# A change to a kernel

A Trainium2 kernel in raw Bass. Each change is traced through the code before it is run; then its result is given, and at the end why.

## The inputs

From the reference program:

~~~python
kernel_name = 'mk_gps_d1_gnn_r8_d5b3b2'
~~~

The reference program's inputs, by name, type and shape:

~~~text
x: float32 [1250, 512]
src: int32 [21250]
dst: int32 [21250]
L0_gnn_W1: float32 [512, 512]
L0_gnn_b1: float32 [512]
L0_gnn_W2: float32 [512, 512]
L0_gnn_b2: float32 [512]
L0_mix_w: float32 [256, 512]
L0_mix_Wkqv: float32 [512, 1536]
L0_mix_bkqv: float32 [1536]
L0_mix_Wo: float32 [512, 512]
L0_mix_bo: float32 [512]
L0_mix_W1: float32 [512, 512]
L0_mix_b1: float32 [512]
L0_mix_W2: float32 [512, 512]
L0_mix_b2: float32 [512]
L0_mix_g1: float32 [512]
L0_mix_be1: float32 [512]
L0_mix_g2: float32 [512]
L0_mix_be2: float32 [512]
L0_ffn_router_w: float32 [512, 8]
L0_ffn_router_b: float32 [8]
L0_ffn_gate_up_proj: float32 [8, 512, 2048]
L0_ffn_gate_up_proj_bias: float32 [8, 2048]
L0_ffn_down_proj: float32 [8, 1024, 512]
L0_ffn_down_proj_bias: float32 [8, 512]
~~~

## The kernel

This version passes the check below. Parts that the changes do not touch are left out, as marked.

~~~python
from contextlib import ExitStack
import concourse.bass as bass
from concourse import mybir
ALU = mybir.AluOpType
ACT = mybir.ActivationFunctionType
AX_X = mybir.AxisListType.X
F32 = mybir.dt.float32
F32R = mybir.dt.float32r
BF16 = mybir.dt.bfloat16
I32 = mybir.dt.int32
U32 = mybir.dt.uint32
I16 = mybir.dt.int16
P = 128
BANK = 512
EPS = 1e-5
ATT_EPS = 1e-8
def bass_gps_gnn_performer_moe(nc, x, src, dst, gw1, gb1, gw2, gb2, w, wkqv, bkqv, wo, bo, w1, b1, w2, b2,
                               g1, be1, g2, be2, rw, rb, wgu, bgu, wd, bd, out):
    N, D = x.shape
    E = src.shape[0]
    M = w.shape[0]
    NX = rw.shape[1]
    I = wd.shape[1]
    TOP = 2
    NT = -(-N // P)
    KD = D // P
    KM = M // P
    KI = I // P
    LAST = N - (NT - 1) * P
    ET = -(-E // P)
    EFULL = E // P
    EREST = E - EFULL * P
    NOWHERE = 2047
    SLOTS = (TOP * N + NX * (P - 1)) // P
    SLOTS_MIN = -(-TOP * N // P)
    RING = 4
    assert D == BANK and EREST and ET + RING - 1 <= 2 * P and M % P == 0
    def rows(t):
        return P if t < NT - 1 else LAST
    COLS = [(a, min(BANK, N - a)) for a in range(0, N, BANK)]
    NC = len(COLS)
    TPC = BANK // P
    a_n = 0
    def a_stage(n):
        nonlocal a_n
        a_n += n
        return a_n - n
    A_VEC = a_stage(1)
    A_WT = a_stage(KM)
    A_XMT = a_stage(KD * NC)
    A_Z = a_stage(KD * NC)
    A_R = a_stage(KD * NC)
    A_KQ = a_stage(2 * KD * NC)
    A_KP = a_stage(NT)
    A_QP = a_stage(NT)
    A_QPT = a_stage(KM * NC)
    A_KPTV = a_stage(KM)
    A_ATT = a_stage(KD * NC)
    A_H = a_stage(KD * NC)
    A_G = a_stage(KD * NC)
    A_X2T = a_stage(NT)
    A_END = a_n
    D_EDGE, D_RANGE, D_XDK, D_V = 0, 1, 2, 3
    D_XDQ = D_V + NT
    D_KSUM = D_XDQ + 1
    D_Y = D_KSUM + 1
# ... lines 67 to 71 left out
            d_last += 1
        if t >= 2:
            D_LOG[t - 2] = d_last
            d_last += 1
    D_RANK = d_last
    D_SLOT = D_RANK + 1
    with ExitStack() as ctx:
        def sb(name, shape, dt=F32):
            return ctx.enter_context(nc.sbuf_tensor(name, shape, dt))
        def sem(name):
            return ctx.enter_context(nc.semaphore(name))
        xr = sb("x_rows", [P, NT, D])
        r1 = sb("r1", [P, NT * D])
        HALF = 2 * KD * N + NT * M
        assert NT * N <= HALF
        B2, B4 = HALF, HALF + KD * N
        B5 = B4 + 2 * NT * M
        arena_at = nc.sbuf_base
        arena = sb("arena", [P, B5 + NT * D])
        CW = KD * BANK
        GC, DC = 2 * I // BANK, KI // KD
        assert D == BANK and KD * BANK == CW and 2 * (GC + DC) * CW + 2 * I + 2 * D <= B5 + NT * D
        w_sp = nc.alloc_sbuf_tensor_at("weights_split", [P, GC + DC, 2, CW], F32R, offset=arena_at)
        aT_sp = nc.alloc_sbuf_tensor_at("act_split", [P, 2, I], F32R, offset=arena_at + 8 * (GC + DC) * CW)
        xT_sp = nc.alloc_sbuf_tensor_at("rows_split", [P, 2, D], F32R, offset=arena_at + 8 * (GC + DC) * CW + 8 * I)
        wa = sb("weights", [P, 5 * KD * D + KD * M + 3 * D + 4 * P])
        def t3(ap, n):
            return ap.rearrange("p (a b) -> p a b", a=n)
        xn = t3(r1[:, :], NT)
        v = xn
        cT = t3(arena[:, 0:NT * N], NT)
        kT = t3(arena[:, 0:KD * N], KD)
        qT = t3(arena[:, KD * N:2 * KD * N], KD)
        kp = t3(arena[:, 2 * KD * N:HALF], NT)
        kptvT = t3(arena[:, 0:KM * D], KM)
        yhat = t3(arena[:, 0:NT * D], NT)
        w_raw = t3(arena[:, 0:KM * D], KM)
        o = KM * D
        e_int = arena[:, o:o + 4 * P].bitcast(I32).rearrange("p (a g c) -> p a g c", a=2, g=2)
        o += 4 * P
        e_f = arena[:, o:o + 4 * P].rearrange("p (a g c) -> p a g c", a=2, g=2)
        o += 4 * P
        e_diag = arena[:, o:o + 4 * P].rearrange("p (a g c) -> p a g c", a=2, g=2)
        xmT = t3(arena[:, B2:B2 + KD * N], KD)
        attT = xmT
        zero = arena[:, B2:B2 + D]
        gT = xmT
        zT = t3(arena[:, B4:B4 + KD * N], KD)
        sq = zT
        hT = zT
        RW = NT * P + P
        ring = t3(arena[:, B4:B4 + RING * RW // 2].bitcast(BF16), RING)
        c_stage = arena[:, B4 + RING * RW // 2:B4 + RING * RW // 2 + N]
        assert RING * RW // 2 + N <= 2 * NT * M
        qp = t3(arena[:, B4:B4 + NT * M], NT)
        qpT = t3(arena[:, B4 + NT * M:B4 + NT * M + KM * N], KM)
        x2 = t3(arena[:, B4:B4 + 2 * D], 2)
        x2T = arena[:, B4 + 2 * D:B4 + 4 * D].rearrange("p (b k c) -> p b k c", b=2, k=KD)
        xm = t3(arena[:, B5:B5 + NT * D], NT)
        rT = t3(arena[:, B5:B5 + KD * N], KD)
        WSZ = KD * D
        gw1_s = t3(wa[:, 0:WSZ], KD)
        ksum, kpsum, qk = (wa[:, i * M:(i + 1) * M] for i in range(3))
        gw2_s = t3(wa[:, WSZ:2 * WSZ], KD)
        EW = N + (NT - 1) * P
        e_id = wa[:, WSZ:WSZ + EW // 2].bitcast(BF16)
        o = WSZ + EW // 2 + 1
        iota16 = wa[:, o:o + NT * P // 2].bitcast(I16)
        assert o + NT * P // 2 <= 2 * WSZ
        kqv_s = t3(wa[:, 2 * WSZ:5 * WSZ], KD)
        wo_s, w1_s, w2_s = (t3(wa[:, (2 + i) * WSZ:(3 + i) * WSZ], KD) for i in range(3))
# ... lines 143 to 145 left out
        BIAS_STEP = WSZ + KD * M
# ... lines 147 to 158 left out
        V_G1, V_BE1, V_G2, V_BE2, V_GB1, V_B1, V_BK, V_BQ = (KD * i for i in range(8))
# ... lines 160 to 170 left out
        sd = sb("sd", [P, NT])
        rstd = sb("rstd", [P, NT])
        rstd2 = sb("rstd2", [P, NT])
        nmr = sb("nmr", [P, NT])
        mm2 = sb("minmax", [P, 4])
        xdn = sb("xdn", [P, 2 * NT])
        den = sb("den", [P, NT])
        rden = sb("rden", [P, NT])
        piota = sb("piota", [P, 1])
        lo_j = sb("lo_j", [P, 1])
        hi_j = sb("hi_j", [P, 1])
        rng = sb("rng", [P, 4])
        rng_i = sb("rng_i", [P, 3], I32)
        place_i = sb("place_i", [P, SLOTS], I32)
        used_i = sb("used_i", [P, NX], I32)
        used_end_i = sb("used_end_i", [P, NX + 1], I32)
        last_i = sb("last_i", [P, 2], I32)
        change_i = sb("change_i", [P, SLOTS], I32)
        pos_i = sb("pos_i", [P, TOP, NT], I32)
        idx_i = sb("idx_i", [P, SLOTS], I32)
        idx_s = sb("idx_s", [P, 1], I32)
        wgt = sb("wgt", [P, TOP, NT])
        logit = sb("logit", [P, NT, NX])
        erow = t3(arena[:, B5:B5 + 5 * 2 * P], 5)
        o = 2 * D
        def r1_take(n):
            nonlocal o
            o += n
            assert o <= NT * D
            return r1[:, o - n:o]
# ... lines 201 to 203 left out
        KT = TOP * NT
# ... lines 205 to 232 left out
        CB = 4
        yg = arena[:, 0:CB * TOP * D].rearrange("p (b k c) -> p b k c", b=CB, k=TOP)
        ob = t3(arena[:, CB * TOP * D:CB * (TOP + 1) * D], CB)
        ps = ctx.enter_context(nc.psum_tensor("ps", [P, 8, BANK], F32))
        x2_d = nc.dram_tensor("x2_scratch", (N, D), F32, kind="Internal").ap()
        y_d = nc.dram_tensor("y_scratch", (SLOTS * P, D), F32, kind="Internal").ap()
# ... lines 239 to 241 left out
        pads = sem("edge_pads")
        dch = sem("dve_chain")
        pch = sem("pool_chain")
        sq_in, sq_out = sem("sqrt_in"), sem("sqrt_out")
        a_in, a_out = sem("act_tile_full"), sem("act_tile_out")
        d_in, d_out = sem("dve_tile_full"), sem("dve_tile_out")
        range_ready = sem("edge_ranges_ready")
        oh_ready, oh_free = sem("onehots_ready"), sem("onehots_free")
        c_full, c_out = sem("counts_full"), sem("counts_out")
        ct_full, ct_out = sem("countsT_full"), sem("countsT_out")
        sq_ready, ks_ready = sem("squares_ready"), sem("keys_sum_ready")
        nmr_ready, xn_ready = sem("nmr_ready"), sem("xn_ready")
        xm_ready, yh_ready = sem("xm_ready"), sem("yhat_ready")
        xy_ready = sem("x_plus_y_ready")
        xn2_ready = sem("xn2_ready")
        st_x2 = [sem(f"x2_stored{i}") for i in range(2)]
        y_ready = sem("y_rows_ready")
        msk_ready, slot_ready, route_ready, exp_in, exp_out = (sem(n) for n in (
            "mask_ready", "slot_onehots_ready", "route_ready", "gate_exp_in", "gate_exp_out"))
        zero_ready, st_zero = sem("zeros_ready"), sem("zeros_stored")
        gu_raw = [sem(f"gate_up_chunk_loaded{i}") for i in range(2)]
        d_raw = [sem(f"down_chunk_loaded{i}") for i in range(DC)]
        b_ld = sem("biases_loaded")
        gu_hi, gu_split, d_hi, d_split = (sem(n) for n in (
            "gate_up_leading", "gate_up_split", "down_leading", "down_split"))
# ... lines 267 to 277 left out
        def tiled(ap):
            return ap.rearrange("(k p) n -> p k n", p=P)
        def one_row(ap):
            return ap.rearrange("(a n) -> a n", a=1)
        @block.sync
        def _(sp):
# ... lines 284 to 290 left out
            sp.dma_start(xr[:, 0:NT - 1, :], tiled(x[0:(NT - 1) * P, :])).then_inc(ld_x, 16)
            sp.dma_start(xr[0:LAST, NT - 1, :], x[(NT - 1) * P:N, :]).then_inc(ld_x, 16)
            sp.dma_start(w_raw, tiled(w)).then_inc(ld_w, 16)
            sp.wait_ge(zero_ready, 1)
            for s in range(SLOTS_MIN, SLOTS):
                sp.dma_start(y_d[s * P:(s + 1) * P, :], zero).then_inc(st_zero, 16)
            for at, vec in ((V_G1, g1), (V_BE1, be1), (V_G2, g2), (V_BE2, be2), (V_GB1, gb1), (V_B1, b1),
                            (V_BK, bkqv[0:2 * D])):
# ... lines 299 to 302 left out
            for to, row in ((bv_b, bkqv[2 * D:3 * D]), (bo_b, bo), (b2_b, b2), (gb2_b, gb2), (rb_b, rb)):
                sp.dma_start(to[:, :], row.partition_broadcast(P)).then_inc(ld_rows, 16)
            sp.dma_start(rw_s[:, :, :], tiled(rw)).then_inc(ld_rows, 16)
            sp.wait_ge(ct_out, NT * (NC + 1))
            sp.dma_start(gw2_s, tiled(gw2)).then_inc(ld_gw2, 16)
            sp.wait_ge(d_in, D_V + NT)
            for to, f in ((wo_s, wo), (w1_s, w1), (w2_s, w2)):
                sp.dma_start(to, tiled(f)).then_inc(ld_ow1w2, 16)
            def load_gate_up(e, c):
                w_e = wgu[bass.ds(e, 1), :, c * BANK:(c + 1) * BANK] if not isinstance(e, int) else \
                    wgu[e:e + 1, :, c * BANK:(c + 1) * BANK]
                sp.dma_start(t3(raw_gu[c % 2], KD), w_e.rearrange("a (k p) n -> p (a k) n", p=P))\
                    .then_inc(gu_raw[c % 2], 16)
            def load_down(e, h):
                w_e = wd[bass.ds(e, 1), h * CW // KD:(h + 1) * CW // KD, :] if not isinstance(e, int) else \
                    wd[e:e + 1, h * CW // KD:(h + 1) * CW // KD, :]
                sp.dma_start(t3(raw_d[h], KD), w_e.rearrange("a (k p) n -> p (a k) n", p=P)).then_inc(d_raw[h], 16)
# ... lines 320 to 368 left out
        def _(pool):
            n_link = 0
            def link(ins):
                nonlocal n_link
                n_link += 1
                ins.then_inc(pch, 1)
                pool.wait_ge(pch, n_link)
            link(nc.gpsimd.memset(ident[:, :], 0.0))
            nc.gpsimd.affine_select(out=ident[:, :], in_=ident[:, :], compare_op=ALU.not_equal, fill=1.0, base=0,
                                    pattern=[[-1, P]], channel_multiplier=1).then_inc(consts, 1)
            link(nc.gpsimd.memset(ones[:, :], 1.0))
            nc.gpsimd.memset(zero, 0.0).then_inc(zero_ready, 1)
            link(nc.gpsimd.memset(ident_b[:, :], 0.0))
            link(nc.gpsimd.affine_select(out=ident_b[:, :], in_=ident_b[:, :], compare_op=ALU.not_equal, fill=1.0,
                                         base=0, pattern=[[-1, P]], channel_multiplier=1))
            link(nc.gpsimd.iota(piota[:, :], pattern=[[0, 1]], base=0, channel_multiplier=1,
                                allow_small_or_imprecise_dtypes=True))
            nc.gpsimd.iota(iota16[:, :], pattern=[[1, NT * P]], base=0, channel_multiplier=0,
                           allow_small_or_imprecise_dtypes=True).then_inc(consts, 1)
            nc.gpsimd.iota(erow[:, 4, 0:ET], pattern=[[1, ET]], base=0, channel_multiplier=0,
                           allow_small_or_imprecise_dtypes=True).then_inc(consts, 1)
            link(nc.gpsimd.memset(e_id[:, :], 0.0))
            nc.gpsimd.affine_select(out=e_id[:, (NT - 1) * P:NT * P], in_=e_id[:, (NT - 1) * P:NT * P],
                                    compare_op=ALU.not_equal, fill=1.0, base=0, pattern=[[-1, P]],
                                    channel_multiplier=1).then_inc(consts, 1)
            link(nc.gpsimd.memset(ones_b[:, :], 1.0))
            nc.gpsimd.affine_select(out=tri_b[:, :], in_=ones_b[:, :], compare_op=ALU.is_gt, fill=0.0, base=0,
                                    pattern=[[1, P]], channel_multiplier=-1).then_inc(consts, 1)
            pool.wait_ge(ld_rows, 6 * 16)
            link(nc.gpsimd.tensor_tensor(b2_b[:, :], b2_b[:, :], gb2_b[:, :], ALU.add))
            for t in range(NT):
                pool.wait_ge(y_ready, t + 1)
                r = rows(t)
                link(nc.gpsimd.tensor_tensor(xr[0:r, t, :], xr[0:r, t, :], v[0:r, t, :], ALU.add))
                nc.gpsimd.tensor_tensor(xr[0:r, t, :], xr[0:r, t, :], b2_b[0:r, :], ALU.add).then_inc(xy_ready, 1)
            pool.wait_ge(xy_ready, NT)
            nc.gpsimd.iota(iota1[:, :], pattern=[[1, NX]], base=1, channel_multiplier=0,
                           allow_small_or_imprecise_dtypes=True).then_inc(consts, 1)
            nc.gpsimd.iota(iota_s[:, :], pattern=[[1, SLOTS]], base=0, channel_multiplier=0,
                           allow_small_or_imprecise_dtypes=True).then_inc(consts, 1)
            nc.gpsimd.iota(t3(tile_no, TOP), pattern=[[0, TOP], [1, NT]], base=0, channel_multiplier=0,
# ... lines 410 to 414 left out
            for c in range(GC):
                pool.wait_ge(gu_hi, c + 1)
                nc.gpsimd.tensor_tensor(w_sp[:, c, 1, :], raw_gu[c % 2], w_sp[:, c, 0, :].bitcast(F32), ALU.subtract)\
                    .then_inc(gu_split, 1)
            for h in range(DC):
                pool.wait_ge(d_hi, h + 1)
                nc.gpsimd.tensor_tensor(w_sp[:, GC + h, 1, :], raw_d[h], w_sp[:, GC + h, 0, :].bitcast(F32),
                                        ALU.subtract).then_inc(d_split, 1)
            pool.wait_ge(route_ready, 1)
            for i in range(2):
                pool.wait_ge(st_x2[i], 16 * (NT // 2))
            last = nc.gpsimd.value_load(last_i[0:1, 1:2], min_val=SLOTS_MIN - 1, max_val=SLOTS - 1)
            pool.sem_inc(xt_full, 1)
            with pool.Fori(0, last + 1) as s:
                pool.wait_ge(xt_full, s + 1)
                nc.gpsimd.tensor_copy(idx_s[:, :], idx_i[:, bass.ds(s, 1)]).then_inc(idx_ready, 1)
                pool.wait_ge(idx_ready, s + 1)
                pool.sem_inc(pool_passed, 1)
                nc.gpsimd.indirect_dma_start(xs, None, x2_d, bass.IndirectOffsetOnAxis(ap=idx_s[:, :], axis=0),
                                             bounds_check=N - 1).then_inc(gath, 16)
                pool.wait_ge(gath, (s + 1) * 16)
            pool.wait_ge(y_st, nc.gpsimd.snap((last + 3) * 16))
            pool.sem_inc(pool_passed, 1)
            for t in range(NT):
                r = rows(t)
                if t >= CB:
                    pool.wait_ge(o_ready, t - CB + 1)
                for k in range(TOP):
                    nc.gpsimd.indirect_dma_start(yg[0:r, t % CB, k, :], None, y_d,
                                                 bass.IndirectOffsetOnAxis(ap=pos_i[0:r, k, t:t + 1], axis=0),
                                                 bounds_check=SLOTS * P - 1).then_inc(cg[t % CB], 16)
        @block.scalar
        def _(act):
            n_sqrt = 0
            def sqrt(a, b):
                nonlocal n_sqrt
                n_sqrt += 1
                act.wait_ge(sq_in, n_sqrt)
                nc.scalar.activation(sd[:, a:b], ve[:, a:b], ACT.Sqrt).then_inc(sq_out, 1)
            def full(n):
                act.wait_ge(a_in, n + 1)
                return ps[:, n % 4, :]
            def linear(to, n0, cols, fn, bias):
                for b in range(KD):
                    for c, (a, m) in enumerate(cols):
                        bank = full(n0 + b * NC + c)
                        nc.scalar.activation(to[:, b, a:a + m], bank[:, 0:m], fn,
                                             bias=vT[:, bias + b:bias + b + 1]).then_inc(a_out, 1)
            nc.scalar.copy(vT[:, :], full(A_VEC)[:, 0:8 * KD]).then_inc(a_out, 1)
            for m in range(KM):
                nc.scalar.copy(wT[:, :, m * P:(m + 1) * P],
                               full(A_WT + m)[:, :].rearrange("p (k c) -> p k c", k=KD)).then_inc(a_out, 1)
            act.wait_ge(a_out, A_VEC + 1)
            def affine(to, n0, scale, bias):
                for b in range(KD):
                    for c, (a, m) in enumerate(COLS):
                        bank = full(n0 + b * NC + c)
                        nc.scalar.activation(to[:, b, a:a + m], bank[:, 0:m], ACT.Identity,
                                             scale=vT[:, scale + b:scale + b + 1],
                                             bias=vT[:, bias + b:bias + b + 1]).then_inc(a_out, 1)
            for j in range(NT + 1):
                if j < NT:
                    act.wait_ge(c_full, j + 1)
                    if j:
                        act.wait_ge(ct_full, NC * j)
                    for c, (a, m) in enumerate(COLS):
                        nc.scalar.copy(c_stage[:, a:a + m], ps[:, 3 * (j % 2) + c, 0:m]).then_inc(c_out, 1)
                if j == 0:
                    sqrt(0, NT)
                    sqrt(0, NT)
                    for t in range(NT):
                        r = rows(t)
                        if t == 0:
                            act.wait_ge(nmr_ready, 1)
                        nc.scalar.activation(xn[0:r, t, :], xr[0:r, t, :], ACT.Identity, scale=rstd[0:r, t:t + 1],
                                             bias=nmr[0:r, t:t + 1]).then_inc(xn_ready, 1)
                if j == 1:
                    act.wait_ge(xn_ready, NT)
                    act.wait_ge(nmr_ready, 2)
                    for t in range(NT):
                        r = rows(t)
                        nc.scalar.activation(xm[0:r, t, :], xn[0:r, t, :], ACT.Copy,
                                             scale=rstd2[0:r, t:t + 1]).then_inc(xm_ready, 1)
                if j < NT:
                    for g in range(NC):
                        n = NC * j + g
                        act.wait_ge(ct_full, n + 1)
                        bank = ps[:, 6 + n % 2, :].rearrange("p (k c) -> p k c", k=TPC)
                        r = rows(j)
                        whole = min(TPC, NT - 1 - TPC * g)
                        nc.scalar.copy(cT[:, TPC * g:TPC * g + whole, j * P:j * P + r], bank[:, 0:whole, 0:r])\
                            .then_inc(ct_out, 1)
                        if whole < TPC:
                            nc.scalar.copy(cT[0:LAST, NT - 1, j * P:j * P + r], bank[0:LAST, whole, 0:r])\
                                .then_inc(ct_out, 1)
            act.wait_ge(st_zero, 16 * (SLOTS - SLOTS_MIN))
            affine(xmT, A_XMT, V_G1, V_BE1)
            for b in range(KD):
                for c, (a, m) in enumerate(COLS):
                    nc.scalar.copy(zT[:, b, a:a + m], full(A_Z + b * NC + c)[:, 0:m]).then_inc(a_out, 1)
            linear(rT, A_R, COLS, ACT.Relu, V_GB1)
            linear(kT, A_KQ, COLS, ACT.Identity, V_BK)
            linear(qT, A_KQ + KD * NC, COLS, ACT.Identity, V_BQ)
            for i, (to, n0, d0) in enumerate(((kp, A_KP, D_XDK), (qp, A_QP, D_XDQ))):
                act.wait_ge(d_out, d0 + 1)
                for t in range(NT):
                    r = rows(t)
                    nc.scalar.activation(to[0:r, t, :], full(n0 + t)[0:r, 0:M], ACT.Exp,
                                         bias=xdn[0:r, i * NT + t:i * NT + t + 1]).then_inc(a_out, 1)
            for b in range(KM):
                for c, (a, m) in enumerate(COLS):
                    nc.scalar.copy(qpT[:, b, a:a + m], full(A_QPT + b * NC + c)[:, 0:m]).then_inc(a_out, 1)
            for b in range(KM):
                nc.scalar.copy(kptvT[:, b, :], full(A_KPTV + b)).then_inc(a_out, 1)
            for b in range(KD):
                for c, (a, m) in enumerate(COLS):
                    nc.scalar.copy(attT[:, b, a:a + m], full(A_ATT + b * NC + c)[:, 0:m]).then_inc(a_out, 1)
            for c in range(NC):
                sqrt(TPC * c, min(TPC * c + TPC, NT))
            affine(hT, A_H, V_G2, V_BE2)
            linear(gT, A_G, COLS, ACT.Gelu, V_B1)
            def gate_up_hi(i, c):
                act.wait_ge(gu_raw[c % 2], i * 32 + 16 * (c // 2 + 1))
                nc.scalar.copy(w_sp[:, c, 0, :], raw_gu[c % 2]).then_inc(gu_hi, 1)
            def down_hi(i, h):
                act.wait_ge(d_raw[h], i * 16 + 16)
                nc.scalar.copy(w_sp[:, GC + h, 0, :], raw_d[h]).then_inc(d_hi, 1)
            gate_up_hi(0, 0)
            gate_up_hi(0, 1)
            for t in range(NT + 1):
# ... lines 545 to 548 left out
                if t >= 1:
                    r = rows(t - 1)
                    nc.scalar.copy(x2T[:, (t - 1) % 2, :, 0:r],
                                   full(A_X2T + t - 1)[:, :].rearrange("p (k c) -> p k c", k=KD)[:, :, 0:r])\
                        .then_inc(a_out, 1)
            act.wait_ge(exp_in, 1)
            nc.scalar.activation(ex2[:, 1, :], ex2[:, 0, :], ACT.Exp).then_inc(exp_out, 1)
# ... lines 556 to 561 left out
            def xsT_out(s):
                act.wait_ge(xt_full, s + 2)
                if not (isinstance(s, int) and s == 0):
                    act.wait_ge(gu_full, s * GC)
                nc.scalar.copy(xT_sp[:, 0, :], ps[:, 7, :]).then_inc(xt_hi, 1)
            def slot(s, prev, nxt):
                if nxt:
# ... lines 569 to 588 left out
            def change_down(s):
                changed = nc.scalar.value_load(change_i[0:1, bass.ds(s - 1, 1)], min_val=0, max_val=1)
                i = nc.scalar.snap(nc.scalar.value_load(place_i[0:1, bass.ds(s, 1)], min_val=0, max_val=NX - 1))
                with act.If(changed):
                    act.wait_ge(dn_full, s)
                    for h in range(DC):
                        down_hi(i, h)
            def aT_out(n):
                for h in range(2):
                    act.wait_ge(at_full, 2 * n + h)
                    nc.scalar.copy(aT_sp[:, 0, h * BANK:(h + 1) * BANK], ps[:, 4 + h, :]).then_inc(at_hi, 1)
            def store(n):
                act.wait_ge(slot_done, n + 1)
                act.wait_ge(y_st, 16 * (n + 1))
                act.dma_start(y_d[bass.ds((n - 1) * P, P), :], ybuf[:, (n - 1) % 2, :]).then_inc(y_st, 16)
# ... lines 604 to 620 left out
        def _(dve):
            n_link = 0
            def link(ins):
                nonlocal n_link
                n_link += 1
                ins.then_inc(dch, 1)
                dve.wait_ge(dch, n_link)
            def full(n):
                dve.wait_ge(d_in, n + 1)
                return ps[:, 4 + n % 4, :]
            n_sqrt = 0
            def stats(t, rows_of):
                r = rows(t)
                link(nc.vector.bn_stats(st6[0:r, t, :], rows_of[0:r, t, :]))
                link(nc.vector.bn_aggr(mv[0:r, t, :], st6[0:r, t, :]))
            def rstds(a, b):
                nonlocal n_sqrt
                n_sqrt += 1
                nc.vector.tensor_scalar(ve[:, a:b], mv[:, a:b, 1], EPS, None, ALU.add).then_inc(sq_in, 1)
                dve.wait_ge(sq_out, n_sqrt)
                link(nc.vector.reciprocal(rstd[:, a:b], sd[:, a:b]))
            def normed(to, rows_of, t):
                r = rows(t)
                return nc.vector.tensor_scalar(to, rows_of[0:r, t, :], mv[0:r, t, 0:1], rstd[0:r, t:t + 1],
                                               ALU.subtract, ALU.mult)
# ... lines 646 to 668 left out
                                                in1=erow[0:NT, 1, 0:ET], op0=ALU.add, op1=ALU.mult))
            link(nc.vector.tensor_scalar(erow[0:NT, 3, 0:ET], erow[0:NT, 4, 0:ET], -1.0, float(ET), ALU.mult, ALU.add))
            link(nc.vector.tensor_tensor(erow[0:NT, 3, 0:ET], erow[0:NT, 3, 0:ET], erow[0:NT, 1, 0:ET], ALU.mult))
            link(nc.vector.tensor_reduce(rng[0:NT, 0:1], erow[0:NT, 3, 0:ET], AX_X, ALU.max))
            link(nc.vector.tensor_reduce(rng[0:NT, 1:2], erow[0:NT, 2, 0:ET], AX_X, ALU.max))
            link(nc.vector.tensor_scalar(rng[0:NT, 2:3], rng[0:NT, 0:1], -1.0, float(ET), ALU.mult, ALU.add))
            link(nc.vector.tensor_scalar(rng[0:NT, 2:3], rng[0:NT, 2:3], float(ET - 1), None, ALU.min))
            link(nc.vector.scalar_tensor_tensor(out=rng[0:NT, 3:4], in0=rng[0:NT, 2:3], scalar=1.0,
                                                in1=rng[0:NT, 1:2], op0=ALU.add, op1=ALU.max))
            link(nc.vector.tensor_copy(rng_i[0:NT, 0:2], rng[0:NT, 2:4]))
            link(nc.vector.scalar_tensor_tensor(out=rng_i[0:NT, 2:3], in0=rng[0:NT, 3:4], scalar=256.0,
                                                in1=rng[0:NT, 2:3], op0=ALU.mult, op1=ALU.add))
            dve.sem_inc(range_ready, 1)
            dve.sem_inc(d_out, 2)
            ranges = [[nc.vector.snap(nc.vector.value_load(rng_i[j:j + 1, i:i + 1], min_val=i, max_val=ET - 1 + i))
                       for i in range(2)] for j in range(NT)]
            made = nc.vector.alloc_register("onehots_made")
            nc.vector.reg_mov(made, 0)
            for j in range(NT):
                with dve.Fori(*ranges[j], RING) as i:
                    k = nc.vector.snap(made, min_val=0, max_val=NT * (ET + RING))
                    for b in range(RING):
                        dve.wait_ge(oh_free, k + (b + 1))
                        nc.vector.tensor_scalar(ring[:, b, 0:N], iota16[:, 0:N], srcT[:, bass.ds(i + b, 1)], None,
                                                ALU.is_equal)
                        nc.vector.tensor_scalar(ring[:, b, NT * P:RW], iota16[:, j * P:(j + 1) * P],
                                                dstT[:, bass.ds(i + b, 1)], None, ALU.is_equal).then_inc(oh_ready, 1)
                    nc.vector.reg_add(made, made, RING)
                if j == 0:
# ... lines 698 to 705 left out
                    link(nc.vector.tensor_tensor(ve[:, :], ve[:, :], rstd[:, :], ALU.mult))
                    nc.vector.tensor_scalar(ve[:, :], ve[:, :], EPS, None, ALU.add).then_inc(sq_in, 1)
                if j == 1:
                    dve.wait_ge(sq_out, n_sqrt)
                    nc.vector.reciprocal(rstd2[:, :], sd[:, :]).then_inc(nmr_ready, 1)
            dve.wait_ge(a_out, A_KQ + KD * NC)
            def squares(xT):
                for b in range(KD):
                    ins = nc.vector.tensor_tensor(sq[:, b, :], xT[:, b, :], xT[:, b, :], ALU.mult)
                    link(ins)
                    if b:
                        ins = nc.vector.tensor_tensor(sq[:, 0, :], sq[:, 0, :], sq[:, b, :], ALU.add)
                        if b < KD - 1:
                            link(ins)
                ins.then_inc(sq_ready, 1)
            squares(kT)
            nc.vector.tensor_scalar(xdn[:, 0:NT], full(D_XDK)[:, 0:NT], -0.5, None, ALU.mult).then_inc(d_out, 1)
            dve.wait_ge(a_out, A_KQ + 2 * KD * NC)
            squares(qT)
            dve.wait_ge(ld_rows, 6 * 16)
            for t in range(NT):
                r = rows(t)
                nc.vector.tensor_tensor(v[0:r, t, :], full(D_V + t)[0:r, :], bv_b[0:r, :], ALU.add).then_inc(d_out, 1)
            nc.vector.tensor_scalar(xdn[:, NT:2 * NT], full(D_XDQ)[:, 0:NT], -0.5, None, ALU.mult).then_inc(d_out, 1)
            dve.wait_ge(a_out, A_KP + NT)
            for t in range(1, NT):
                r = rows(t)
# ... lines 733 to 737 left out
            link(nc.vector.memset(den[:, :], 1.0))
            dve.wait_ge(a_out, A_QP + NT)
            for t in range(NT):
                r = rows(t)
# ... lines 742 to 786 left out
            def across(ap, n):
                return ap.unsqueeze(len(ap.shape)).to_broadcast([*ap.shape, n])
            def down_by(ap, *n):
                for _ in n:
                    ap = ap.unsqueeze(1)
                return ap.to_broadcast([P, *n, ap.shape[-1]])
# ... lines 793 to 859 left out
            def place_of(s):
                return nc.vector.snap(nc.vector.value_load(place_i[0:1, bass.ds(s, 1)] if not isinstance(s, int) else
                                                           place_i[0:1, s:s + 1], min_val=0, max_val=NX - 1))
            def gate_up_lo(i, c):
                dve.wait_ge(gu_hi, i * GC + (c + 1))
                nc.vector.tensor_tensor(w_sp[:, c, 1, :], raw_gu[c % 2], w_sp[:, c, 0, :].bitcast(F32), ALU.subtract)\
                    .then_inc(gu_split, 1)
            def down_lo(i, h):
                dve.wait_ge(d_hi, i * DC + (h + 1))
                nc.vector.tensor_tensor(w_sp[:, GC + h, 1, :], raw_d[h], w_sp[:, GC + h, 0, :].bitcast(F32),
                                        ALU.subtract).then_inc(d_split, 1)
            def xsT_lo(n):
                dve.wait_ge(xt_hi, n)
                nc.vector.tensor_tensor(xT_sp[:, 1, :], ps[:, 7, :], xT_sp[:, 0, :].bitcast(F32), ALU.subtract)\
                    .then_inc(xt_out, 1)
            def aT_lo(n):
                for h in range(2):
                    dve.wait_ge(at_hi, 2 * n + h)
                    nc.vector.tensor_tensor(aT_sp[:, 1, h * BANK:(h + 1) * BANK], ps[:, 4 + h, :],
                                            aT_sp[:, 0, h * BANK:(h + 1) * BANK].bitcast(F32), ALU.subtract)\
                        .then_inc(at_out, 1)
# ... lines 881 to 912 left out
            def finish(n):
                h = nc.vector.snap(place_of(n - 1) % 2)
                dve.wait_ge(dn_full, n)
                dve.wait_ge(y_st, 16 * n)
                nc.vector.tensor_tensor(r1[:, bass.ds(((n - 1) % 2) * D, D)], ps[:, 6, :],
                                        bd_b[:, bass.ds(h * D, D)], ALU.add).then_inc(slot_done, 1)
            def change_down(s):
                changed = nc.vector.value_load(change_i[0:1, bass.ds(s - 1, 1)], min_val=0, max_val=1)
                i = place_of(s)
                with dve.If(changed):
                    for h in range(DC):
                        down_lo(i, h)
# ... lines 925 to 951 left out
        def _(pe):
            mm, tr = nc.tensor.matmul, nc.tensor.transpose
            def a_tile(n):
                if n >= 4:
                    pe.wait_ge(a_out, n - 3)
                return ps[:, n % 4, :]
            def d_tile(n):
                if n >= 4:
                    pe.wait_ge(d_out, n - 3)
                return ps[:, 4 + n % 4, :]
            def to_cols(n0, rows_of, ready, nb):
                for b in range(nb):
                    for c, (a, m) in enumerate(COLS):
                        bank = a_tile(n0 + b * NC + c)
                        for t in range(TPC * c, min(TPC * c + TPC, NT)):
                            ready(t)
                            r = rows(t)
                            q = tr(bank[:, (t - TPC * c) * P:(t - TPC * c) * P + r], rows_of[0:r, t, b * P:(b + 1) * P],
                                   ident[0:r, 0:r])
                        q.then_inc(a_in, 1)
            def layer(n0, wt, xT, nk, col0=0):
                for b in range(KD):
                    for c, (a, m) in enumerate(COLS):
                        bank = a_tile(n0 + b * NC + c)
                        for k in range(nk):
                            q = mm(bank[:, 0:m], wt[:, k, col0 + b * P:col0 + (b + 1) * P], xT[:, k, a:a + m],
                                   start=(k == 0), stop=(k == nk - 1))
                        q.then_inc(a_in, 1)
            pe.wait_ge(consts, 1)
            pe.wait_ge(dch, 2)
# ... lines 982 to 989 left out
                q = mm(bank[0:NT, i * P:(i + 1) * P], ones[:, 0:NT], e_diag[:, i // 2, i % 2, :], start=True, stop=True)
            q.then_inc(d_in, 1)
            pe.wait_ge(ld_vec, 7 * 16)
            tr(a_tile(A_VEC)[:, 0:8 * KD], vrow[:, :], ident[0:8 * KD, 0:8 * KD]).then_inc(a_in, 1)
            pe.wait_ge(ld_w, 16)
            for m in range(KM):
                bank = a_tile(A_WT + m)
                for k in range(KD):
                    q = tr(bank[:, k * P:(k + 1) * P], w_raw[:, m, k * P:(k + 1) * P], ident[:, :])
                q.then_inc(a_in, 1)
            pe.wait_ge(consts, 5)
            pe.wait_ge(range_ready, 1)
            pe.wait_ge(a_out, A_XMT)
            pe.wait_ge(d_out, D_RANGE + 1)
            pe.sem_inc(oh_free, RING)
            def range_of(j):
                both = nc.tensor.snap(nc.tensor.value_load(rng_i[j:j + 1, 2:3], min_val=256, max_val=256 * ET + ET - 1))
                return nc.tensor.snap(both % 256), nc.tensor.snap(both >> 8)
            ahead = range_of(0)
            used = nc.tensor.alloc_register("onehots_used")
            nc.tensor.reg_mov(used, 0)
            def turn_counts(j):
                for g in range(NC):
                    n = NC * j + g
                    pe.wait_ge(c_out, NC * j + g + 1)
                    if n >= 2:
                        before = n - 2
                        pe.wait_ge(ct_out, (NC + 1) * (before // NC) + (before % NC + 1 if before % NC < NC - 1 else NC + 1))
                    bank = ps[:, 6 + n % 2, :]
                    for i in range(TPC * g, min(TPC * g + TPC, NT)):
                        r = rows(i)
                        q = tr(bank[0:r, (i - TPC * g) * P:(i - TPC * g + 1) * P], c_stage[:, i * P:i * P + r], ident[:, :])
                    q.then_inc(ct_full, 1)
            for j in range(NT):
# ... lines 1024 to 1030 left out
                with pe.Fori(*edge_range, RING) as i:
                    k = nc.tensor.snap(used, min_val=0, max_val=NT * (ET + RING))
                    for b in range(RING):
                        pe.wait_ge(oh_ready, k + (b + 1))
                        for c, (a, m) in enumerate(COLS):
                            q = mm(banks[c], ring[:, b, NT * P:RW], ring[:, b, a:a + m],
                                   start=False, stop=True, skip_group_check=True)
                        q.then_inc(oh_free, 1)
                    nc.tensor.reg_add(used, used, RING)
                pe.wait_ge(oh_free, nc.tensor.snap(used, min_val=1, max_val=NT * (ET + RING)) + RING)
                pe.sem_inc(c_full, 1)
                if j >= 1:
                    turn_counts(j - 1)
            turn_counts(NT - 1)
            pe.wait_ge(ct_out, (NC + 1) * NT)
            to_cols(A_XMT, xm, lambda t: pe.wait_ge(xm_ready, t + 1), KD)
            for b in range(KD):
                for c, (a, m) in enumerate(COLS):
                    bank = a_tile(A_Z + b * NC + c)
                    for i in range(NT):
                        r = rows(i)
                        q = mm(bank[:, 0:m], xn[0:r, i, b * P:(b + 1) * P], cT[0:r, i, a:a + m],
                               start=(i == 0), stop=(i == NT - 1))
                    q.then_inc(a_in, 1)
            pe.wait_ge(a_out, A_Z + KD * NC)
            pe.wait_ge(ld_gw1, 16)
            layer(A_R, gw1_s, zT, KD)
            pe.wait_ge(ld_kqv, 16)
            layer(A_KQ, kqv_s, xmT, KD)
            layer(A_KQ + KD * NC, kqv_s, xmT, KD, D)
            def squares(n, count):
                pe.wait_ge(sq_ready, count)
                bank = d_tile(n)
                for t in range(NT):
                    r = rows(t)
                    q = mm(bank[0:r, t:t + 1], sq[:, 0, t * P:t * P + r], ones[:, 0:1], start=True, stop=True)
                q.then_inc(d_in, 1)
# ... lines 1068 to 1076 left out
            for n0, xT in ((A_KP, kT), (A_QP, qT)):
                for t in range(NT):
                    r = rows(t)
                    bank = a_tile(n0 + t)
                    for k in range(KD):
                        q = mm(bank[0:r, 0:M], xT[:, k, t * P:t * P + r], wT[:, k, :], start=(k == 0), stop=(k == KD - 1))
                    q.then_inc(a_in, 1)
            to_cols(A_QPT, qp, lambda t: pe.wait_ge(a_out, A_QP + t + 1), KM)
            pe.wait_ge(ks_ready, 1)
            mm(d_tile(D_KSUM)[:, 0:M], ones[:, :], kpsum, start=True, stop=True).then_inc(d_in, 1)
            pe.wait_ge(d_out, D_V + NT)
            for b in range(KM):
                bank = a_tile(A_KPTV + b)
                for t in range(NT):
                    r = rows(t)
                    q = mm(bank, kp[0:r, t, b * P:(b + 1) * P], v[0:r, t, :], start=(t == 0), stop=(t == NT - 1))
                q.then_inc(a_in, 1)
            pe.wait_ge(a_out, A_QPT + KM * NC)
            pe.wait_ge(a_out, A_KPTV + KM)
            layer(A_ATT, kptvT, qpT, KM)
            pe.wait_ge(ld_ow1w2, 3 * 16)
            pe.wait_ge(a_out, A_ATT + KD * NC)
            for t in range(NT):
                r = rows(t)
# ... lines 1101 to 1104 left out
            to_cols(A_H, yhat, lambda t: pe.wait_ge(yh_ready, t + 1), KD)
            pe.wait_ge(a_out, A_H + KD * NC)
            layer(A_G, w1_s, hT, KD)
            pe.wait_ge(a_out, A_G + KD * NC)
            pe.wait_ge(ld_gw2, 16)
            for t in range(NT + 2):
# ... lines 1111 to 1151 left out
            def place_of(s):
                return nc.tensor.snap(nc.tensor.value_load(place_i[0:1, bass.ds(s, 1)] if not isinstance(s, int) else
                                                           place_i[0:1, s:s + 1], min_val=0, max_val=NX - 1))
            def turn_xs(n):
                pe.wait_ge(gath, 16 * n)
                for k in range(KD):
                    q = tr(ps[:, 7, k * P:(k + 1) * P], xs[:, k * P:(k + 1) * P], ident[:, :])
                q.then_inc(xt_full, 1)
            def split_product(bank, rows_sp, at, c, first, last):
                for k in range(KD):
                    for n, (a, b) in enumerate(((0, 0), (0, 1), (1, 0))):
                        q = mm(bank, rows_sp[:, a, at + k * P:at + (k + 1) * P],
                               w_sp[:, c, b, k * BANK:(k + 1) * BANK],
                               start=(first and k == 0 and n == 0), stop=(last and k == KD - 1 and n == 2))
                return q
            def gate_up(s, place, chunks, first=False):
                for c in chunks:
                    if c == 0:
                        pe.wait_ge(xt_out, s + 1)
                    if c % 2 == 0 and not first:
                        pe.wait_ge(*((g_out, s) if c == 0 else (gu_out, 2 * s)))
                    pe.wait_ge(gu_split, place * GC + (c + 2))
                    split_product(ps[:, c, :], xT_sp, 0, c, True, True).then_inc(gu_full, 1)
            def turn_act(n):
                pe.wait_ge(a_ready, n)
                for h in range(2):
                    for k in range(4):
                        i = 4 * h + k
                        q = tr(ps[:, 4 + h, k * P:(k + 1) * P], a_s[:, i * P:(i + 1) * P], ident[:, :])
                    q.then_inc(at_full, 1)
            def down(n):
                place = place_of(n - 1)
                pe.wait_ge(slot_done, n)
                for h in range(DC):
                    pe.wait_ge(d_split, place * DC + (DC + h + 1))
                    pe.wait_ge(at_out, 2 * n + h)
                    q = split_product(ps[:, 6, :], aT_sp, h * BANK, GC + h, h == 0, h == DC - 1)
                q.then_inc(dn_full, 1)
# ... lines 1190 to 1206 left out
_INS = ['x', 'src', 'dst', 'L0_gnn_W1', 'L0_gnn_b1', 'L0_gnn_W2', 'L0_gnn_b2', 'L0_mix_w', 'L0_mix_Wkqv',
# ... lines 1208 to 1210 left out
_OUTS = [((1250, 512), 'float32')]
def kernel(**inputs):
# ... lines 1213 to 1218 left out
    for name in _INS:
        a = _np.ascontiguousarray(inputs[name])
        arrays[f"in_{name}_dram"] = a
        args.append(nc.dram_tensor(f"in_{name}_dram", a.shape, _mybir.dt.from_np(a.dtype), kind="ExternalInput").ap())
    for i, (shape, dtype) in enumerate(_OUTS):
        dt = _mybir.dt.from_np(_np.dtype(dtype))
        args.append(nc.dram_tensor(f"out_{i}_dram", shape, dt, kind="ExternalOutput").ap())
# ... lines 1226 to 1230 left out
~~~

## The check

Each version is built for the chip and then run in the instruction-level simulator with its race detector on. The run must end, and the outputs must be finite and agree with the reference within bounds. A version can fail by a data race, a semaphore race, a deadlock, NaN or inf, wrong values, a read of memory that it has not written, or a refusal by the build. The simulator fills memory that was never written with NaN and refuses most reads of bytes that still belong to an earlier tile.

## Change 1, to the kernel above

~~~diff
--- before.py
+++ after.py
@@ -30,6 +30,8 @@
     ET = -(-E // P)
     EFULL = E // P
     EREST = E - EFULL * P
+    LONG_SHIFT = 5
+    assert (P << LONG_SHIFT) <= 1 << 12
     NOWHERE = 2047
     SLOTS = (TOP * N + NX * (P - 1)) // P
     SLOTS_MIN = -(-TOP * N // P)
@@ -47,8 +49,8 @@
         return a_n - n
     A_VEC = a_stage(1)
     A_WT = a_stage(KM)
+    A_Z = a_stage(KD * NC)
     A_XMT = a_stage(KD * NC)
-    A_Z = a_stage(KD * NC)
     A_R = a_stage(KD * NC)
     A_KQ = a_stage(2 * KD * NC)
     A_KP = a_stage(NT)
@@ -81,10 +83,12 @@
         def sem(name):
             return ctx.enter_context(nc.semaphore(name))
         xr = sb("x_rows", [P, NT, D])
+        r1_at = nc.sbuf_base
         r1 = sb("r1", [P, NT * D])
         HALF = 2 * KD * N + NT * M
         assert NT * N <= HALF
-        B2, B4 = HALF, HALF + KD * N
+        XL = -(-NT * N // 8) * 8
+        B2, B4 = HALF, max(HALF + KD * N, XL + NT * D)
         B5 = B4 + 2 * NT * M
         arena_at = nc.sbuf_base
         arena = sb("arena", [P, B5 + NT * D])
@@ -97,9 +101,11 @@
         wa = sb("weights", [P, 5 * KD * D + KD * M + 3 * D + 4 * P])
         def t3(ap, n):
             return ap.rearrange("p (a b) -> p a b", a=n)
-        xn = t3(r1[:, :], NT)
-        v = xn
+        v = t3(r1[:, :], NT)
         cT = t3(arena[:, 0:NT * N], NT)
+        cT_r = nc.alloc_sbuf_tensor_at("countsT_short", [P, NT, N], F32R, offset=arena_at)
+        xh = nc.alloc_sbuf_tensor_at("xn_leading", [P, NT, D], F32R, offset=r1_at)
+        xl = nc.alloc_sbuf_tensor_at("xn_rest", [P, NT, D], F32R, offset=arena_at + 4 * XL)
         kT = t3(arena[:, 0:KD * N], KD)
         qT = t3(arena[:, KD * N:2 * KD * N], KD)
         kp = t3(arena[:, 2 * KD * N:HALF], NT)
@@ -127,7 +133,8 @@
         qpT = t3(arena[:, B4 + NT * M:B4 + NT * M + KM * N], KM)
         x2 = t3(arena[:, B4:B4 + 2 * D], 2)
         x2T = arena[:, B4 + 2 * D:B4 + 4 * D].rearrange("p (b k c) -> p b k c", b=2, k=KD)
-        xm = t3(arena[:, B5:B5 + NT * D], NT)
+        xn = t3(arena[:, B5:B5 + NT * D], NT)
+        xm = xn
         rT = t3(arena[:, B5:B5 + KD * N], KD)
         WSZ = KD * D
         gw1_s = t3(wa[:, 0:WSZ], KD)
@@ -180,7 +187,7 @@
         lo_j = sb("lo_j", [P, 1])
         hi_j = sb("hi_j", [P, 1])
         rng = sb("rng", [P, 4])
-        rng_i = sb("rng_i", [P, 3], I32)
+        rng_i = sb("rng_i", [P, 4], I32)
         place_i = sb("place_i", [P, SLOTS], I32)
         used_i = sb("used_i", [P, NX], I32)
         used_end_i = sb("used_end_i", [P, NX + 1], I32)
@@ -251,6 +258,7 @@
         ct_full, ct_out = sem("countsT_full"), sem("countsT_out")
         sq_ready, ks_ready = sem("squares_ready"), sem("keys_sum_ready")
         nmr_ready, xn_ready = sem("nmr_ready"), sem("xn_ready")
+        xh_ready, xl_ready = sem("xn_leading_ready"), sem("xn_rest_ready")
         xm_ready, yh_ready = sem("xm_ready"), sem("yhat_ready")
         xy_ready = sem("x_plus_y_ready")
         xn2_ready = sem("xn2_ready")
@@ -394,6 +402,12 @@
             link(nc.gpsimd.memset(ones_b[:, :], 1.0))
             nc.gpsimd.affine_select(out=tri_b[:, :], in_=ones_b[:, :], compare_op=ALU.is_gt, fill=0.0, base=0,
                                     pattern=[[1, P]], channel_multiplier=-1).then_inc(consts, 1)
+            pool.wait_ge(st_zero, 16 * (SLOTS - SLOTS_MIN))
+            for t in range(NT):
+                r = rows(t)
+                pool.wait_ge(xh_ready, t + 1)
+                nc.gpsimd.tensor_tensor(xl[0:r, t, :], xn[0:r, t, :], xh[0:r, t, :].bitcast(F32), ALU.subtract)\
+                    .then_inc(xl_ready, 1)
             pool.wait_ge(ld_rows, 6 * 16)
             link(nc.gpsimd.tensor_tensor(b2_b[:, :], b2_b[:, :], gb2_b[:, :], ALU.add))
             for t in range(NT):
@@ -472,6 +486,12 @@
                         nc.scalar.activation(to[:, b, a:a + m], bank[:, 0:m], ACT.Identity,
                                              scale=vT[:, scale + b:scale + b + 1],
                                              bias=vT[:, bias + b:bias + b + 1]).then_inc(a_out, 1)
+            act.wait_ge(range_ready, 1)
+            long_ranges = nc.scalar.alloc_register("long_ranges")
+            nc.scalar.reg_mov(long_ranges, 0)
+            for j in range(NT):
+                nc.scalar.reg_add(long_ranges, long_ranges,
+                                  nc.scalar.value_load(rng_i[j:j + 1, 3:4], min_val=0, max_val=ET >> LONG_SHIFT))
             for j in range(NT + 1):
                 if j < NT:
                     act.wait_ge(c_full, j + 1)
@@ -488,11 +508,14 @@
                             act.wait_ge(nmr_ready, 1)
                         nc.scalar.activation(xn[0:r, t, :], xr[0:r, t, :], ACT.Identity, scale=rstd[0:r, t:t + 1],
                                              bias=nmr[0:r, t:t + 1]).then_inc(xn_ready, 1)
+                    for t in range(NT):
+                        act.wait_ge(xn_ready, t + 1)
+                        nc.scalar.copy(xh[0:rows(t), t, :], xn[0:rows(t), t, :]).then_inc(xh_ready, 1)
                 if j == 1:
-                    act.wait_ge(xn_ready, NT)
                     act.wait_ge(nmr_ready, 2)
                     for t in range(NT):
                         r = rows(t)
+                        act.wait_ge(xl_ready, t + 1)
                         nc.scalar.activation(xm[0:r, t, :], xn[0:r, t, :], ACT.Copy,
                                              scale=rstd2[0:r, t:t + 1]).then_inc(xm_ready, 1)
                 if j < NT:
@@ -502,16 +525,21 @@
                         bank = ps[:, 6 + n % 2, :].rearrange("p (k c) -> p k c", k=TPC)
                         r = rows(j)
                         whole = min(TPC, NT - 1 - TPC * g)
-                        nc.scalar.copy(cT[:, TPC * g:TPC * g + whole, j * P:j * P + r], bank[:, 0:whole, 0:r])\
-                            .then_inc(ct_out, 1)
-                        if whole < TPC:
-                            nc.scalar.copy(cT[0:LAST, NT - 1, j * P:j * P + r], bank[0:LAST, whole, 0:r])\
+                        def turned(to):
+                            nc.scalar.copy(to[:, TPC * g:TPC * g + whole, j * P:j * P + r], bank[:, 0:whole, 0:r])\
                                 .then_inc(ct_out, 1)
+                            if whole < TPC:
+                                nc.scalar.copy(to[0:LAST, NT - 1, j * P:j * P + r], bank[0:LAST, whole, 0:r])\
+                                    .then_inc(ct_out, 1)
+                        with act.If_eq(long_ranges, 0):
+                            turned(cT_r)
+                        with act.If_ne(long_ranges, 0):
+                            turned(cT)
             act.wait_ge(st_zero, 16 * (SLOTS - SLOTS_MIN))
-            affine(xmT, A_XMT, V_G1, V_BE1)
             for b in range(KD):
                 for c, (a, m) in enumerate(COLS):
                     nc.scalar.copy(zT[:, b, a:a + m], full(A_Z + b * NC + c)[:, 0:m]).then_inc(a_out, 1)
+            affine(xmT, A_XMT, V_G1, V_BE1)
             linear(rT, A_R, COLS, ACT.Relu, V_GB1)
             linear(kT, A_KQ, COLS, ACT.Identity, V_BK)
             linear(qT, A_KQ + KD * NC, COLS, ACT.Identity, V_BQ)
@@ -678,6 +706,10 @@
             link(nc.vector.tensor_copy(rng_i[0:NT, 0:2], rng[0:NT, 2:4]))
             link(nc.vector.scalar_tensor_tensor(out=rng_i[0:NT, 2:3], in0=rng[0:NT, 3:4], scalar=256.0,
                                                 in1=rng[0:NT, 2:3], op0=ALU.mult, op1=ALU.add))
+            link(nc.vector.tensor_tensor(rng_i[0:NT, 3:4], rng_i[0:NT, 1:2], rng_i[0:NT, 0:1], ALU.subtract))
+            link(nc.vector.tensor_scalar(rng_i[0:NT, 3:4], rng_i[0:NT, 3:4], LONG_SHIFT, None, ALU.arith_shift_right))
+            link(nc.vector.scalar_tensor_tensor(out=rng_i[0:NT, 2:3], in0=rng_i[0:NT, 3:4], scalar=65536.0,
+                                                in1=rng_i[0:NT, 2:3], op0=ALU.mult, op1=ALU.add))
             dve.sem_inc(range_ready, 1)
             dve.sem_inc(d_out, 2)
             ranges = [[nc.vector.snap(nc.vector.value_load(rng_i[j:j + 1, i:i + 1], min_val=i, max_val=ET - 1 + i))
@@ -1003,8 +1035,13 @@
             pe.wait_ge(d_out, D_RANGE + 1)
             pe.sem_inc(oh_free, RING)
             def range_of(j):
-                both = nc.tensor.snap(nc.tensor.value_load(rng_i[j:j + 1, 2:3], min_val=256, max_val=256 * ET + ET - 1))
-                return nc.tensor.snap(both % 256), nc.tensor.snap(both >> 8)
+                word = nc.tensor.snap(nc.tensor.value_load(rng_i[j:j + 1, 2:3], min_val=256,
+                                                           max_val=((ET >> LONG_SHIFT) + 1 << 16) - 1))
+                nc.tensor.reg_add(long_ranges, long_ranges, nc.tensor.snap(word >> 16))
+                return (nc.tensor.snap(word % 256, min_val=0, max_val=ET - 1),
+                        nc.tensor.snap((word >> 8) % 256, min_val=1, max_val=ET))
+            long_ranges = nc.tensor.alloc_register("long_ranges")
+            nc.tensor.reg_mov(long_ranges, 0)
             ahead = range_of(0)
             used = nc.tensor.alloc_register("onehots_used")
             nc.tensor.reg_mov(used, 0)
@@ -1043,15 +1080,22 @@
                     turn_counts(j - 1)
             turn_counts(NT - 1)
             pe.wait_ge(ct_out, (NC + 1) * NT)
+            pe.wait_ge(xl_ready, NT)
+            def neighbours(first, second, counts):
+                for b in range(KD):
+                    for c, (a, m) in enumerate(COLS):
+                        bank = a_tile(A_Z + b * NC + c)
+                        for i in range(NT):
+                            r = rows(i)
+                            for part in (first, second):
+                                q = mm(bank[:, 0:m], part[0:r, i, b * P:(b + 1) * P], counts[0:r, i, a:a + m],
+                                       start=(i == 0 and part is first), stop=(i == NT - 1 and part is second))
+                        q.then_inc(a_in, 1)
+            with pe.If_eq(long_ranges, 0):
+                neighbours(xh, xl, cT_r)
+            with pe.If_ne(long_ranges, 0):
+                neighbours(xh.bitcast(F32), xl.bitcast(F32), cT)
             to_cols(A_XMT, xm, lambda t: pe.wait_ge(xm_ready, t + 1), KD)
-            for b in range(KD):
-                for c, (a, m) in enumerate(COLS):
-                    bank = a_tile(A_Z + b * NC + c)
-                    for i in range(NT):
-                        r = rows(i)
-                        q = mm(bank[:, 0:m], xn[0:r, i, b * P:(b + 1) * P], cT[0:r, i, a:a + m],
-                               start=(i == 0), stop=(i == NT - 1))
-                    q.then_inc(a_in, 1)
             pe.wait_ge(a_out, A_Z + KD * NC)
             pe.wait_ge(ld_gw1, 16)
             layer(A_R, gw1_s, zT, KD)
~~~

### Trace

1. The hunks in order.
- Setup: `LONG_SHIFT = 5` and an assert, 128<<5 = 4096 <= 4096.
- Stage numbers: `A_Z` is now allocated before `A_XMT`.
- Memory: `r1_at`, `XL`, larger `B4`; of `v` and `xn`, `v` alone now names r1; new views `cT_r`, `xh` (over r1) and `xl` (arena at XL); `xn` and `xm` share the arena at B5.
- `rng_i` grows to 4 columns; semaphores `xh_ready`, `xl_ready` are new.
- Pool: computes `xl = xn - xh`.
- Activation queue: sums `long_ranges`, copies `xh`, waits `xl_ready` before `xm`, writes counts to `cT_r` or `cT` under an If, and swaps the zT copies with `affine(xmT, ...)`.
- Vector queue: three more linked instructions fill `rng_i` column 3 and repack column 2.
- PE: `range_of` unpacks three fields; Z products run before the xm transposes, with two terms per row tile.

2. Real numbers. The output is 1250 x 512, so N = 1250, D = 512, NT = 10, LAST = 98, KD = 4, NC = 3, KD*NC = 12. KM stays symbolic. Old: A_VEC = 0, A_WT = 1, A_XMT = 1+KM, A_Z = 13+KM. New: A_Z = 1+KM, A_XMT = 13+KM, A_R = 25+KM as before.

3. Do the views collide? XL = 12504 floats, byte offset a multiple of 32. xl covers 12504 to 17624. cT ends at 12500. B4 >= XL + 5120 = 17624, so ring and c_stage start at or after the end of xl. `zero` begins at HALF = 10000 + 10M, which is at least 11280, and may lie in xl's range; its readers are the zero stores, and the Pool has `pool.wait_ge(st_zero, 16 * (SLOTS - SLOTS_MIN))` before the first xl write. That wait closes it.

4. Is `erow`, at B5, still live when xn is written there? The range chain is linked on the vector queue and ends before `dve.sem_inc(range_ready, 1)`; the Activation queue now waits `range_ready` and later `c_full` before xn. The printed erow reads end before it. Lines 646 to 668 are partly left out.

5. xh, xl, xm. The xh copy for t waits `xn_ready` t+1; the Pool waits `xh_ready` t+1 and so sees both xn and xh. At j = 1 xm overwrites xn in place, after `act.wait_ge(xl_ready, t + 1)`; for t = 0, 5, 9 the values are 1, 6, 10. No Pool read of xn remains. For the last tile all use 98 rows, as the matmul does with `part[0:r, ...]`. Does the Pool's later `b2_b` work hold anything up? It follows the xl loop and feeds later stages only.

6. Packing. Column 3 is (end - start) >> 5, at most ET >> 5, and column 2 gets 65536 times it plus the old word. ET <= 253 gives at most 7*65536 + 65000, below 2^24, so the fp32 datapath is exact. `word % 256`, `(word >> 8) % 256` and `word >> 16` recover the fields. A start up to ET-1 fits 8 bits, and an end up to ET also. The Trainium skill does not say how the builder takes an integer immediate on an arithmetic shift; that remains a small build doubt. `xh.bitcast(F32)` on a whole tensor is another.

7. F32R operands: xh, xl and cT_r are written by engine instructions into F32R tensors, and both matmul operands are F32R in the short branch and F32 in the long one. The leading part and remainder together keep xn's precision if counts are small integers. The accumulation group starts only at i = 0 with `first` and ends at i = 9 with `second`. `part is first` compares the same objects passed in, so the flags are right.

8. Later consumers of the swapped stages. Activation copies zT for tiles 1+KM to 12+KM, then xmT for 13+KM to 24+KM, matching PE order. xmT overwrites xl only after an xm transpose has signalled `a_in`; matmuls complete in program order by the Trainium skill's TensorE page, so the Z reads are finished. `pe.wait_ge(a_out, A_Z + KD * NC)` now asks for 13+KM, which covers zT. Is xmT complete for `layer(A_KQ, ...)`? A_KQ = 37+KM, and its first a_tile waits a_out >= 34+KM, beyond 25+KM. This closes.

9. Every other use of the swapped names is still due. Before the counts, PE executes the unchanged lines `pe.wait_ge(range_ready, 1)`, `pe.wait_ge(a_out, A_XMT)`, `pe.wait_ge(d_out, D_RANGE + 1)`, `pe.sem_inc(oh_free, RING)`. The second line meant "all wT tiles evacuated": old target 1+KM. Its new target is 13+KM. Can a_out reach it here?

10. The a_out increments on the Activation queue in order: one for vT, KM for wT, making 1+KM. Next comes `act.wait_ge(a_out, A_VEC + 1)`, satisfied, then the range loads, then j = 0 with `act.wait_ge(c_full, 1)`. The count loop increments c_out, sq_out, xn_ready, xh_ready, xm_ready and ct_out, never a_out. The next a_out increment is the zT copy, after the loop, and needs `full(A_Z)`, that is a_in >= 2+KM.

11. Who raises c_full? Only PE, with `pe.sem_inc(c_full, 1)` after its one-hot loop, which stands after the wait of step 9. a_in beyond 1+KM also comes from PE, in `neighbours`. So PE waits for a_out 13+KM, stuck at 1+KM, while Activation waits for c_full = 1, stuck at 0. The vector queue waits `oh_free` >= 1, posted only after PE's wait, and the Pool waits `xh_ready`. No other engine's printed code increments a_out. With KM = 2, for instance, PE needs 15 and the count is 3.

12. Could left-out lines help? PE lines 982 to 989 lie before the vrow transpose and belong to the edge ranges; Activation's path between wT and c_full is printed in full. The target short by 12 is KD*NC, exactly the moved stage, so nothing hidden supplies it.

13. Weighing. The buffer moves and the two-part product close. The stage swap left one wait whose name no longer means "end of A_WT". The stall holds on every schedule, for every input, before any count is made. The build doubts of step 6 rank second: they would be met earlier but are only possible. The forecast is a hang with PE at the a_out wait.

Verdict before the run: it deadlocks (chance of passing: 3 in 100).

### Result

The version deadlocked.

~~~text
DeadlockException: Deadlock detected!
simulate(): machine quiescent with 28 timeline(s) still parked — deadlock:
  core 0 I-326: parked on SemWait { wait: SyncWait { sync_type: semaphore, id: 130, ant_name: Some("xn_leading_ready"), wait_mode: sem_ge_imm, wait_value: Some(1), wait_reg: None }, receive_overhead_ns: 35 }
  core 0 I-3914: parked on SemWait { wait: SyncWait { sync_type: semaphore, id: 116, ant_name: Some("act_tile_out"), wait_mode: sem_ge_imm, wait_value: Some(15), wait_reg: None }, receive_overhead_ns: 12 }
  core 0 I-629: parked on SemWait { wait: SyncWait { sync_type: semaphore, id: 122, ant_name: Some("counts_full"), wait_mode: sem_ge_imm, wait_value: Some(1), wait_reg: None }, receive_overhead_ns: 8 }
[cut]
~~~

## Trying a fix

Steps 9 to 11 found it: `act_tile_out` awaits 15, which is `A_XMT` with KM = 2, while `counts_full` awaits 1. The message is cut. The early wait needs only wT, so `A_WT + KM`, 3, is its target; later `a_out` targets still fit.

~~~diff
--- before.py
+++ after.py
@@ -1032,5 +1032,5 @@
             pe.wait_ge(consts, 5)
             pe.wait_ge(range_ready, 1)
-            pe.wait_ge(a_out, A_XMT)
+            pe.wait_ge(a_out, A_WT + KM)
             pe.wait_ge(d_out, D_RANGE + 1)
             pe.sem_inc(oh_free, RING)
~~~

The vT copy and the KM wT copies raise `a_out` to 3 without any count, so PE passes, posts `oh_free` and can reach `c_full`. Increments beyond 3 need `a_in` from PE after this wait. No space or count is added. The run now reaches the branches, the F32R products and the reused buffers for the first time; their printed orders close, but a left-out wait on a swapped name could remain. Chance of passing: 86 in 100.

The patched version passed the check.

The pass confirms the target `A_WT + KM`, so the patch cures the fault; the patched version was not run on a chip. It restores the old wait value, adds no order and gives up no overlap or part of the change. No other printed `a_out` wait needs mending: `A_Z + KD * NC` still covers the zT copies that `layer(A_R, ...)` reads. Waits on left-out lines were not read.

## Why change 1 failed

The rule comes from the code: the target of a `wait_ge` must be reachable by increments that do not depend on what the waiter does after the wait. Before the change `A_XMT` directly followed the wT stages, so its number was also the count of finished vT and wT tiles. A chip would be harmed too: the Trainium skill's page on debugging hangs names an unsatisfiable set of semaphore waits as a cause.

The trace in hindsight. The forecast of a deadlock was right, and steps 9 to 11 decided it. The build doubts of step 6 were settled when the failing version built and reached the simulator. Step 4 rested partly on left-out lines, as it said; the patched version's pass showed no fault there.

To carry over. When a change reorders stage numbers that are handed out by a running counter, recompute every wait that uses a stage name as a count of finished tiles, including the unchanged ones, and check that the new target can be reached before the waiter's own later work.
